# A change to a kernel

A Trainium2 kernel in Tile. Each change is traced through the code before it is run; then its result is given, and at the end why.

## The inputs

From the reference program:

~~~python
kernel_name = 'mk_macaron_d2_jaxref_r4_a1a2ec'
~~~

The reference program's inputs, by name, type and shape:

~~~text
L0_attn_x: float32 [8, 512, 256]
L0_attn_Wv: float32 [256, 256]
L0_attn_Wk: float32 [256, 256]
L0_attn_bk: float32 [256]
L0_attn_Wq: float32 [256, 256]
L0_attn_bq: float32 [256]
L0_attn_Wo: float32 [256, 256]
L0_ffn_w_gate: float32 [704, 256]
L0_ffn_w_up: float32 [704, 256]
L0_ffn_w_down: float32 [256, 704]
L1_attn_wq: float32 [256, 256]
L1_attn_aq: float32 [16, 256]
L1_attn_bq: float32 [256, 16]
L1_attn_wk: float32 [256, 256]
L1_attn_ak: float32 [16, 256]
L1_attn_bk: float32 [256, 16]
L1_attn_wv: float32 [256, 256]
L1_attn_av: float32 [16, 256]
L1_attn_bv: float32 [256, 16]
L1_attn_wo: float32 [256, 256]
L1_attn_ao: float32 [16, 256]
L1_attn_bo: float32 [256, 16]
L1_ffn_gamma_x: float32 [256]
L1_ffn_gamma_slot: float32 [256]
L1_ffn_slot_embeds: float32 [8, 128, 256]
L1_ffn_w1: float32 [256, 1024]
L1_ffn_w2: float32 [1024, 256]
~~~

## The kernel

This version passes the check below. Parts that the changes do not touch are left out, as marked.

~~~python
from contextlib import ExitStack
import numpy as np
import concourse.bacc as bacc
import concourse.bass as bass
import concourse.tile as tile
from concourse import mybir
from concourse._compat import with_exitstack
from concourse.bass_utils import run_bass_kernel_spmd
from concourse.masks import make_identity
FP = mybir.dt.float32
BF = mybir.dt.bfloat16
I32 = mybir.dt.int32
AF = mybir.ActivationFunctionType
ALU = mybir.AluOpType
AX = mybir.AxisListType
PSUM = bass.MemoryType.PSUM
P = 128
D = 256
KD = D // P
S = 512
NT = S // P
FF = 704
FH = FF // 2
NFC = (FF + P - 1) // P
HEADS = 16
HD = D // HEADS
HPT = P // HD
RANK = 16
SLOTS = 1024
NS = SLOTS // P
HID = 1024
NH = HID // P
DECAY = 0.99
LN_EPS = 1e-5
NORM_EPS = 1e-12
QBLK = 16
SHRINK = 1.0 - 2.0**-22
FLOOR = 1.2 * 2.0**22
STEEP = (2.0**22 / 5.7) ** 0.5
WIDE = 5
NARROW = 6
XBUFS = 4
HIDS = 2
SLACK = 0.3
SHARE = {"front": 1.0, "back": 0.9, "experts": 1.15}
BEHIND = 60.0
AFTER = 40.0
class Meter:
    LOADS = {AF.Exp: "exp", AF.Gelu: "gelu", AF.Silu: "silu", AF.Sigmoid: "sigmoid"}
    HOP = 0.12
    BYTES, LANDS = 220e3, 1.4
    RUN = 0.0036
    STRETCH = 3.413
    HOLE = 0.3
    def __init__(self, nc):
        self._nc = nc
        self.at = dict.fromkeys(("PE", "DVE", "ACT", "POOL", "SP"), 0.0)
        self._written, self._used = {}, {}
        self._table, self._mode = None, None
        self.end, self.last = 0.0, None
        self.moved = 0.0
        self.far = set()
        self.stretch, self.worked, self.full = self.STRETCH, 0.0, False
        self.banks = set()
# ... lines 65 to 68 left out
        self.scalar = _Engine(self, "ACT", nc.scalar)
        self.gpsimd = _Engine(self, "POOL", nc.gpsimd)
        self.sync = _Engine(self, "SP", nc.sync)
    def used(self, t):
        return self._used.get(t.tensor.name, 0.0)
    def not_before(self, t, at):
        for k in self._pieces(t):
            self._used[k] = (None, at)
    def _pieces(self, x):
        if x.tensor.name in self.far:
            return [(x.tensor.name, 0)]
        pitch, free = x.ap[0][0], x.ap[1:]
        first = x.offset % pitch if pitch else x.offset
        last = first + sum(s * (n - 1) for s, n in free)
        return [(x.tensor.name, k) for k in range(first // 512, last // 512 + 1)]
    def begins(self, engine, aps):
        at = self.at[engine]
        for x in aps:
            if x is aps[0] and x.tensor.name in self.far:
                continue
            for k in self._pieces(x):
                who, t = self._written.get(k, (engine, 0.0))
                at = max(at, t if who == engine else t + self.HOP)
        for k in self._pieces(aps[0]) if aps[0].tensor.name not in self.far else ():
            who, t = self._used.get(k, (engine, 0.0))
            at = max(at, t if who == engine else t + self.HOP)
        return at
    def emit(self, engine, op, call, args, kwargs):
        aps = [x for x in (*args, *kwargs.values()) if isinstance(x, bass.AP)]
        if engine == "DVE" and self.fill:
            while self.begins(engine, aps) > self.at[engine] + self.HOLE and self.fill():
                pass
        at, cost = self.begins(engine, aps), self.cost(engine, op, args, kwargs, aps)
        if self.shares(engine, op, aps):
            other = self.holds["POOL" if engine == "DVE" else "DVE"]
            for a, b in sorted(other):
                if a < at + cost and at < b:
                    at = b
            other[:] = [x for x in other if x[1] > at - 20.0]
            self.holds[engine].append((at, at + cost))
        cost *= self.slow(at, cost) if engine == "PE" else 1.0
        at += cost
        self.at[engine] = self.end = at
# ... lines 112 to 124 left out
    def shares(self, engine, op, aps):
        if engine == "DVE":
            ins = sum(x.tensor.name not in self.banks for x in aps[1:])
            return ins > 1 or (op == "tensor_scalar" and self.banks.isdisjoint(x.tensor.name for x in aps))
        return engine == "POOL" and len(aps) > 1
    def slow(self, at, cost):
        while at >= self.stretch:
            if self.worked < 0.05 * self.STRETCH:
                self.full = False
            elif self.worked > 0.9 * self.STRETCH:
                self.full = True
            self.stretch, self.worked = self.stretch + self.STRETCH, 0.0
        times = 1.0 if self.full else 2.0
        self.worked += cost * times
        return times
    def flush(self):
        kept, self.kept = self.kept, None
        for x in kept or ():
            self.emit(*x)
    def cost(self, engine, op, args, kwargs, aps):
# ... lines 145 to 174 left out
class _Engine:
    def __init__(self, meter, name, engine):
        self._meter, self._name, self._engine = meter, name, engine
    def __getattr__(self, op):
        call = getattr(self._engine, op)
        def emit(*args, **kwargs):
            m = self._meter
            if self._name == "PE" and m.kept:
                m.flush()
                m.kept = []
            if self._name != "PE" and m.kept is not None:
                m.kept.append((self._name, op, call, args, kwargs))
            else:
                m.emit(self._name, op, call, args, kwargs)
        return emit
class Lane:
    def __init__(self, name):
        self.name = name
        self.units = []
        self.gen = None
        self.banks, self.needs, self.token = "", (), False
        self.later = []
        self.spent = 0.0
        self.places = [0, 1]
        self.slabs, self.narrow, self.held = None, NARROW, None
class Chain:
    def __init__(self, steps, needs=(), places=None, first=False):
        self.steps, self.needs, self.places = list(steps), needs, places
        self.place = None
        self.ready = 0.0
        self.first = first
@with_exitstack
def macaron(ctx: ExitStack, tc: tile.TileContext, a: dict, out: bass.AP):
    nc = Meter(tc.nc)
    B = out.shape[0]
    const = ctx.enter_context(tc.tile_pool(name="const", bufs=1))
    xres = ctx.enter_context(tc.tile_pool(name="xres", bufs=1))
    small = ctx.enter_context(tc.tile_pool(name="small", bufs=6))
    psum = ctx.enter_context(tc.tile_pool(name="psum", bufs=1, space=PSUM))
    slab = ctx.enter_context(tc.tile_pool(name="slab", bufs=1))
    dram = ctx.enter_context(tc.tile_pool(name="dram", bufs=1, space=bass.MemoryType.DRAM))
    ctx.enter_context(tc.manual_schedule())
    W = D + 1
    free = {"p": [(0.0, k) for k in range(3)], "o": [(0.0, k) for k in range(2)]}
    taken, kept = [], {}
    def take(kind, name, shape, keep=False):
        at, slot = free[kind].pop(0)
        t = psum.tile(shape, FP, tag=f"{kind}{slot}", name=name, bufs=1)
        nc.not_before(t, at)
        nc.banks.add(t.tensor.name)
        if keep:
            kept[name] = kind, slot, t
        else:
            taken.append((kind, slot, t))
        return t
    def pair(name):
        return take("p", name, [P, 2, 512])
    def one(name, keep=False):
        return take("o", name, [P, 512], keep)
    def drop(name):
        taken.append(kept.pop(name))
    def settle():
        for kind, slot, t in taken:
            free[kind].append((nc.used(t), slot))
            free[kind].sort()
        taken.clear()
    def wide(lane, name, *shape):
        return shaped(lane.slabs.tile([P, 1104], FP, tag=f"wide_{lane.name}", name=name, bufs=WIDE), shape)
    def narrow(lane, name, *shape):
        return shaped(lane.slabs.tile([P, 512], FP, tag=f"narrow_{lane.name}", name=name, bufs=lane.narrow), shape)
    def shaped(t, shape):
        n = int(np.prod(shape))
        if len(shape) == 1:
            return t[:, :n]
        if len(shape) == 2:
            return t[:, :n].rearrange("p (a b) -> p a b", b=shape[1])
        return t[:, :n].rearrange("p (a b c) -> p a b c", b=shape[1], c=shape[2])
    xs = {}
    def load_x(b):
        xs[b] = xres.tile([P, NT, D], FP, tag="x", name=f"x{b}", bufs=XBUFS)
        nc.sync.dma_start(out=xs[b], in_=a["L0_attn_x"][b].rearrange("(c p) d -> p c d", p=P))
    def store_x(b):
        nc.sync.dma_start(out=out[b].rearrange("(c p) d -> p c d", p=P), in_=xs.pop(b))
    def weight(name, shape, src, pool=const):
        t = pool.tile(shape, FP, tag=name, name=name)
        nc.sync.dma_start(out=t, in_=src)
        return t
    def rows(src):
        return src.rearrange("(c p) d -> p c d", p=P)
    ident = const.tile([P, P], FP, tag="ident", name="ident")
    make_identity(tc.nc, ident)
    identb = const.tile([P, P], BF, tag="identb", name="identb")
    nc.vector.tensor_copy(identb, ident)
    causalb = const.tile([P, 2, P], BF, tag="causalb", name="causalb")
    causalT = const.tile([P, P], FP, tag="causalT", name="causalT")
    for t, pattern, cm in ((causalb, [[0, 2], [-1, P]], 1), (causalT, [[1, P]], -1)):
        nc.gpsimd.memset(t, 0.0)
        nc.gpsimd.affine_select(
            out=t, in_=t, pattern=pattern, compare_op=ALU.is_ge, fill=-1e30, base=0, channel_multiplier=cm
        )
    neghalf = const.tile([P, NS], FP, tag="neghalf", name="neghalf")
    nc.gpsimd.memset(neghalf, -0.5)
    nmx = []
    for u in range(2):
        t = const.tile([P, NT, P], FP, tag=f"nmx{u}", name=f"nmx{u}")
        nc.gpsimd.memset(t, 0.0)
        nmx.append(t)
    def power(src, n, name):
        r = small.tile([P, NS], FP, tag="power", name=name)
        nc.gpsimd.tensor_tensor(out=r[:, :n], in0=src, in1=neghalf[:, :n], op=ALU.pow)
        return r[:, :n]
    ys, numbers = {}, []
    def normalise(lane, b, tiles, unit):
        mixes = unit == "dispatch"
        ys.setdefault(b, {})
        numbers.append(b)
        nm = f"{unit[:3]}_{b}_{len(numbers)}"
        if mixes and not ys[b]:
            ys[b]["all"] = wide(lane, f"y_{nm}", NT, W)
            nc.gpsimd.memset(ys[b]["all"][:, :, D:], 1.0)
        for t in tiles:
            if mixes:
                ys[b][t] = ys[b]["all"][:, t, :D]
            elif unit == "ffn":
                y = narrow(lane, f"y_{nm}_{t}", 2, D)
                ys[b][t], ys[b]["room", t] = y[:, 0, :], y[:, 1, :]
            elif t % 2 == 0:
                y = narrow(lane, f"y_{nm}_{t}", 2, D)
                ys[b][t], ys[b][t + 1] = y[:, 0, :], y[:, 1, :]
        n = len(tiles)
        st = small.tile([P, NT, 6], FP, tag="st", name=f"st_{nm}")
        mv = small.tile([P, NT, 2], FP, tag="mv", name=f"mv_{nm}")
        cs = small.tile([P, NT], FP, tag="cs", name=f"cs_{nm}")
        scale = []
        def moments():
            for k, t in enumerate(tiles):
                nc.vector.bn_stats(out=st[:, k, :], in_=xs[b][:, t, :])
                nc.vector.bn_aggr(out=mv[:, k, :], in_=st[:, k, :])
            nc.vector.tensor_scalar(cs[:, :n], mv[:, :n, 1], LN_EPS, None, ALU.add)
            scale.append(power(cs[:, :n], n, f"rstd_{nm}"))
        def norm():
            rstd = scale.pop()
            nsq = small.tile([P, NT], FP, tag="nsq", name=f"nsq_{nm}")[:, :n]
            nc.vector.tensor_tensor(nsq, rstd, rstd, ALU.mult)
            nc.vector.tensor_tensor(nsq, nsq, mv[:, :n, 1], ALU.mult)
            nc.vector.tensor_scalar(nsq, nsq, float(D), NORM_EPS**2, ALU.mult, ALU.max)
            rn = power(nsq, n, f"rn_{nm}")
            c = small.tile([P, NT], FP, tag="c", name=f"c_{nm}")[:, :n]
            nc.vector.scalar_tensor_tensor(c, rstd, float(D) ** 0.5, rn, ALU.mult, ALU.mult)
            scale.append(c)
        def rows_of_tile(k, t, y):
            nc.vector.tensor_scalar(
                y, xs[b][:, t, :], mv[:, k, 0:1], scale[0][:, k : k + 1], ALU.subtract, ALU.mult
            )
        steps = [(None, moments)] + [(None, norm)] * mixes
        for k, t in enumerate(tiles):
            ys[b].setdefault("tokens", []).append(("y", nm, t))
            steps.append((("y", nm, t), lambda k=k, t=t, y=ys[b][t]: rows_of_tile(k, t, y)))
        lane.later.append(Chain(steps))
    def enter(lane, b, unit):
        yield "", (), None
        for t in range(0, NT, 2):
            normalise(lane, b, (t, t + 1), unit)
    def columns(lane, src, name):
        ps = pair(f"tr_{name}")
        for c in range(NT):
            for d in range(KD):
                nc.tensor.transpose(ps[:, d, c * P : (c + 1) * P], src[c][:, d * P : (d + 1) * P], ident)
        dst = wide(lane, f"yT_{name}", KD, S)
        nc.scalar.copy(dst, ps)
        return dst
    def quantise_steps(v, room, n, name, tiles):
        v3 = v.rearrange("p (n k) -> p n k", k=QBLK)
        big = room.bitcast(BF)
        t = {}
        def largest():
            t["scale"], t["rec"] = tiles(n, name)
            nc.vector.tensor_reduce(t["scale"], v3, AX.X, ALU.max, apply_absolute_value=True)
        def scales():
            nc.vector.tensor_scalar(t["scale"], t["scale"], -1.0 / 6.0, -1e-12, ALU.mult, ALU.min)
            nc.vector.reciprocal(t["rec"], t["scale"])
            nc.vector.tensor_scalar(t["rec"], t["rec"], -SHRINK, None, ALU.mult)
        def times(kind):
            nc.vector.tensor_tensor(v3, v3, t[kind].unsqueeze(2).to_broadcast([P, n, QBLK]), ALU.mult)
        def rounded(op):
            nc.vector.scalar_tensor_tensor(v, big, FLOOR, v, ALU.add, op)
        return [
            largest,
            scales,
            lambda: times("rec"),
            lambda: nc.scalar.activation(big, v, AF.Square, scale=STEEP),
            lambda: rounded(ALU.add),
            lambda: rounded(ALU.subtract),
            lambda: times("scale"),
        ]
    def run(steps):
        for step in steps:
            step()
    BLK = 32
    NB = P // BLK
    def sent(step):
        step.sent = True
        return step
    def through_hbm(turn, dst, n, name):
        t = {}
        def away():
            turn()
            t["d"] = d = dram.tile([P, NB, n], FP, tag=f"d{n}", name=f"d_{name}", bufs=6)
            nc.far.add(d.tensor.name)
            z = dst().rearrange("p (b n) -> p b n", b=NB)
            to = d.rearrange("(b i) a n -> i b a n", b=NB)
            for k in range(NB):
                nc.sync.dma_start(out=to[:, :, k, :], in_=z[BLK * k : BLK * (k + 1)])
        def back():
            nc.sync.dma_start(out=dst(), in_=t["d"].rearrange("p a n -> p (a n)"))
        return [away, sent(back)]
    def blocks(dst, src):
        nc.vector.transpose(dst, src)
    few = const.tile([P, BLK], FP, tag="few", name="few")
    nc.gpsimd.memset(few, 0.0)
    def spread_later(lane, fill_few, n, rows, needs, token, name):
        t = {}
        def away():
            z = small.tile([P, BLK], FP, tag="z", name=f"z_{name}", bufs=2)
            fill_few()
            nc.vector.transpose(z, few)
            t["d"] = d = dram.tile([n, P], FP, tag=f"row{n}", name=f"row_{name}", bufs=6)
            nc.far.add(d.tensor.name)
            for k in range(NB):
                nc.sync.dma_start(out=d[:, BLK * k : BLK * (k + 1)], in_=z[BLK * k : BLK * k + n, :])
        def back():
            row = t["d"].rearrange("(o n) p -> o (n p)", o=1)
            nc.sync.dma_start(out=rows(), in_=row.to_broadcast([P, n * P]))
        lane.later.append(Chain([(None, away), (token, sent(back))], needs, first=True))
    def quantise_later(lane, v, room, n, name, token, needs=()):
        def tiles(n, name):
            return [
                lane.held.tile([P, n], FP, tag=f"{kind}{n}_{lane.name}_{chain.place}", name=f"{kind}_{name}", bufs=1)
                for kind in ("scale", "rec")
            ]
        steps = quantise_steps(v, room, n, name, tiles)
        chain = Chain([(None, step) for step in steps[:-1]] + [(token, steps[-1])], needs, lane.places)
        lane.later.append(chain)
    def project(dst, yT, w, o):
        for d in range(KD):
            nc.tensor.matmul(dst, w[:, d, o * P : (o + 1) * P], yT[:, d, :], start=(d == 0), stop=(d == KD - 1))
    def project_tokens(dst, yT, w, tiles=range(NT)):
        for t in tiles:
            for d in range(KD):
                nc.tensor.matmul(
                    dst[:, t // 2, (t % 2) * D : (t % 2 + 1) * D],
                    yT[:, d, t * P : (t + 1) * P],
                    w[:, d, :],
                    start=(d == 0),
                    stop=(d == KD - 1),
                )
    def tokens(ps):
        return ps.rearrange("p u (c d) -> p (u c) d", c=2)
    w_in = const.tile([P, KD, 2 * FF], FP, tag="w_in", name="w_in")
    w_dn = const.tile([P, NFC, D], FP, tag="w_dn", name="w_dn")
    seT = const.tile([P, KD, SLOTS], FP, tag="seT", name="seT")
    w1g = const.tile([P, KD, HID], FP, tag="w1g", name="w1g")
    Wvo = const.tile([P, KD, D], FP, tag="Wvo", name="Wvo")
    dec = const.tile([P, S], FP, tag="dec", name="dec")
    half = const.tile([P, 2], FP, tag="half", name="half")
    mark = const.tile([P, 2], FP, tag="mark", name="mark")
    unmark = const.tile([P, 2], FP, tag="unmark", name="unmark")
    lora = {n: const.tile([P, KD, D], FP, tag=f"eff{n}", name=f"eff{n}") for n in "qkvo"}
    wt = {}
    def ffn_weights(prep):
        nw = 2 * FF // P
        full, rest = FF // P, FF % P
        gu = prep.tile([P, nw, D], FP, tag="gu", name="gu")
# ... lines 448 to 454 left out
        def room_of(n, name):
            return prep.tile([P, NT * D // 2], FP, tag="e", name=f"e_{name}", bufs=2)[:, : n // 2]
        def in_prep(n, name):
            return [prep.tile([P, n], FP, tag=f"{kind}{n}", name=f"{kind}_{name}") for kind in ("scale", "rec")]
# ... lines 459 to 469 left out
    def other_weights(lane, prep):
        nc.gpsimd.memset(w_dn[FF % P :, NFC - 1, :], 0.0)
        dn = prep.tile([P, KD, FF], FP, tag="dn", name="dn")
        nc.sync.dma_start(out=dn, in_=rows(a["L0_ffn_w_down"]))
        for d in range(KD):
            e = prep.tile([P, FF // 2], FP, tag=f"e{d}", name=f"e_dn_{d}")
# ... lines 476 to 498 left out
        WvT = prep.tile([P, KD, D], FP, tag="WvT", name="WvT")
        ps = one("tr_wv")
# ... lines 501 to 506 left out
        decls = prep.tile([P, NT - 1], FP, tag="decls", name="decls")
# ... lines 508 to 514 left out
        ps = one("wvo")
# ... lines 516 to 551 left out
        gxs = prep.tile([P, KD], FP, tag="gxs", name="gxs")
# ... lines 553 to 555 left out
        ss = prep.tile([P, NS], FP, tag="ss", name="ss")
        sq = prep.tile([P, KD, D], FP, tag="WvT", name="sq")[:, 0, :]
# ... lines 558 to 575 left out
        nm = f"f{tag}_{b}"
        y = ys.pop(b)
        yTs, hs, hTs = {}, {}, {}
        def rows_quantised(t):
            needs = [k for k in y["tokens"] if k[2] == t]
            quantise_later(lane, y[t], y["room", t][:, : D // 2], D // QBLK, f"x_{nm}_{t}", ("x", nm, t), needs)
        def rows_turned(t):
            ps = one(f"tr_{nm}_{t}")
            for d in range(KD):
                nc.tensor.transpose(ps[:, d * P : (d + 1) * P], y[t][:, d * P : (d + 1) * P], ident)
            yTs[t] = y["room", t].rearrange("p (d t) -> p d t", d=KD)
            nc.scalar.copy(yTs[t], ps[:, : KD * P].rearrange("p (d t) -> p d t", d=KD))
# ... lines 588 to 606 left out
        def hidden_turned(t):
            h = hs.pop(t).rearrange("p u n -> p (u n)")
            ps = pair(f"hTp_{nm}_{t}")
            for f in range(NFC):
                nc.tensor.transpose(ps[:, f // 4, (f % 4) * P : (f % 4 + 1) * P], h[:, f * P : (f + 1) * P], ident)
            hTs[t] = hT = wide(lane, f"hT_{nm}_{t}", NFC, P)
            nc.scalar.copy(hT, ps.rearrange("p u (c t) -> p (u c) t", c=4)[:, :NFC, :])
        def down(t):
            hT = hTs.pop(t)
            ps = one(f"dn_{nm}_{t}")
            for f in range(NFC):
                nc.tensor.matmul(ps[:, :D], hT[:, f, :], w_dn[:, f, :], start=(f == 0), stop=(f == NFC - 1))
            xv = xs[b][:, t, :]
            nc.vector.scalar_tensor_tensor(xv, ps[:, :D], 0.5, xv, ALU.mult, ALU.add)
            if after:
                normalise(lane, b, (t,), after)
# ... lines 623 to 640 left out
        nm = f"r_{b}"
        y = ys.pop(b)
        yield "p", tuple(y["tokens"]), ("yT", nm)
        yT = columns(lane, y, nm)
# ... lines 645 to 654 left out
        ps = pair(f"v_{nm}")
# ... lines 656 to 696 left out
    NQ = 4
    QS = SLOTS // NQ
    begun, slotted, drained, mixed = [], set(), set(), set()
    held = {}
    def dispatch(lane, b, tag, ep):
        nm = f"m{tag}_{b}"
# ... lines 703 to 705 left out
        yT = columns(lane, y, nm)
        lg = ep[f"lg{begun.index((b, tag)) % 2}"].tile([P, NS, S], FP, tag="lg", name=f"lg_{nm}")
        smax = small.tile([P, NS], FP, tag="smax", name=f"smax_{nm}", bufs=2)
        sums = small.tile([P, NS], FP, tag="sums", name=f"sums_{nm}", bufs=2)
        most = small.tile([P, NT], FP, tag="most", name=f"most_{nm}", bufs=2)
        eds, later, rb = {}, {}, {}
        def weights(h):
            def one_tile(j):
                jj = j % NT
                if jj == 0:
                    for g in range(2):
                        eds[h, g] = wide(lane, f"ed_{nm}_{h}_{g}", 2 * S)
                e = narrow(lane, f"e_{nm}_{j}", S)
                nc.scalar.activation(
                    e, lg[:, j, :], AF.Exp, bias=smax[:, j : j + 1], accum_out=sums[:, j : j + 1]
                )
                later[j] = e
            def turn(j):
                e = later.pop(j)
                for g in range(2):
                    v = eds[h, g].rearrange("p (b i n j) -> p n i b j", b=NB, i=2, n=NT)
                    blocks(v[:, j % NT], e[:, g * 2 * P : (g + 1) * 2 * P].rearrange("p (i b t) -> p i b t", i=2, b=NB))
            steps = []
            for j in range(h * NT, (h + 1) * NT):
                steps += [(None, lambda j=j: one_tile(j)), (None, lambda j=j: turn(j))]
            ways = [through_hbm(lambda: None, lambda g=g: eds[h, g], 2 * NT * BLK, f"ed_{nm}_{h}_{g}") for g in range(2)]
            last = steps.pop()[1]
            def all_away():
                last()
                for w in ways:
                    w[0]()
            steps.append((("away", nm, h), all_away))
            needs = (("lt", nm, 2 * h), ("lt", nm, 2 * h + 1))
            lane.later.append(Chain(steps, needs, first=True))
            for g in range(2):
                lane.later.append(Chain([(("ed", nm, h, g), ways[g][1])], (("away", nm, h),)))
            def room():
                if h not in rb:
                    rb[h] = narrow(lane, f"rb_{nm}_{h}", S)
                return rb[h]
            def over():
                nc.vector.reciprocal(few[:, :NT], sums[:, h * NT : (h + 1) * NT])
            spread_later(lane, over, NT, room, (("away", nm, h),), ("rb", nm, h), f"rb_{nm}_{h}")
# ... lines 749 to 764 left out
        def highest(j):
            if j == 1:
                top.append(narrow(lane, f"top_{nm}", S))
            nc.vector.tensor_tensor(top[0], lg[:, 0, :] if j == 1 else top[0], lg[:, j, :], ALU.max)
# ... lines 769 to 775 left out
        ps = one(f"nm_{nm}")
# ... lines 777 to 782 left out
        def room_tm():
            if not tms:
                tms.append(narrow(lane, f"tm_{nm}", S))
            return tms[0]
        def mosts():
            nc.vector.tensor_copy(few[:, :NT], most)
        spread_later(lane, mosts, NT, room_tm, (("most", nm),), ("nm", nm), f"nm_{nm}")
        def less(j):
            hs = lg[:, j : j + 2, :]
            nc.vector.tensor_tensor(hs, hs, tms[0].unsqueeze(1).to_broadcast([P, 2, S]), ALU.add)
        def combine(j):
            hs = lg[:, j : j + 2, :]
            nc.scalar.activation(hs, hs, AF.Exp)
        lane.later.append(
            Chain(
                [(None, lambda j=j: less(j)) for j in range(0, NS, 2)]
                + [(("cw", nm) if j == NS - 2 else None, lambda j=j: combine(j)) for j in range(0, NS, 2)],
                (("nm", nm), ("away", nm, 0), ("away", nm, 1)),
            )
        )
        slTs = {}
        def slots(h, d):
            ps = one(f"sl_{nm}_{h}_{d}")
            for i in range(NT):
                nc.tensor.matmul(
                    ps,
                    y["all"][:, i, d * P : (d + 1) * P],
                    eds[h, i // 2].rearrange("p (a i n j) -> p i n a j", a=NB, i=2, n=NT)[:, i % 2],
                    start=(i == 0),
                    stop=(i == NT - 1),
                )
            if d == 0:
                slTs[h] = ep["slT"].tile([P, KD, S], FP, tag="slT", name=f"slT_{nm}_{h}", bufs=2)
            nc.vector.tensor_tensor(slTs[h][:, d, :], ps, rb[h], ALU.mult)
        while begun.index((b, tag)) and begun[begun.index((b, tag)) - 1] not in drained:
            yield None, (), None
        for h in range(2):
# ... lines 820 to 822 left out
        held[b, tag] = slTs, lg
        slotted.add((b, tag))
    def experts(lane, b, tag, ep):
        nm = f"e{tag}_{b}"
        slTs, lg = held.pop((b, tag))
        proc = ep["proc"].tile([P, NS, W], FP, tag="proc", name=f"proc_{nm}")
        nc.gpsimd.memset(proc[:, :, D:], 2.0)
        for q in range(NQ):
            hids = []
            for m in range(NH // 4):
                yield "p", tuple(("slT", b, tag, q // 2, d) for d in range(KD)), ("h", nm, q, m)
                ps = pair(f"h_{nm}_{q}_{m}")
                for c in range(4):
# ... lines 836 to 843 left out
                hid = ep["hid"].tile([P, 4, QS], FP, tag="hid", name=f"hid_{nm}_{q}_{m}", bufs=HIDS)
                nc.scalar.activation(hid, ps.rearrange("p u (c n) -> p (u c) n", c=2), AF.Gelu)
                hids.append(hid)
            if q == NQ - 1:
                drained.add((b, tag))
            yield "o", (("h", nm, q, 0), ("h", nm, q, 1)), ("p", nm, q)
            ps = one(f"p_{nm}_{q}")
            for n in range(NH):
                for c in range(2):
                    nc.tensor.matmul(
                        ps[:, c * D : (c + 1) * D],
                        hids[n // 4][:, n % 4, c * P : (c + 1) * P],
                        wt["2"][:, n, :],
                        start=(n == 0 and c == 0),
                        stop=(n == NH - 1 and c == 1),
                    )
            nc.scalar.copy(proc[:, 2 * q : 2 * q + 2, :D], ps.rearrange("p (c d) -> p c d", c=2))
        for i in range(NT):
            yield "o", tuple(("p", nm, q) for q in range(NQ)) + (("cw", f"m{tag}_{b}"),), None
            po = one(f"mo_{nm}_{i}")
            for j in range(NS):
                nc.tensor.matmul(
                    po[:, :W], lg[:, j, i * P : (i + 1) * P], proc[:, j, :], start=(j == 0), stop=(j == NS - 1)
                )
            rs = small.tile([P, 1], FP, tag="rsc", name=f"rs_{nm}_{i}")
            nc.vector.reciprocal(rs, po[:, D:W])
            xv = xs[b][:, i, :]
            nc.vector.scalar_tensor_tensor(xv, po[:, :D], rs, xv, ALU.mult, ALU.add)
        mixed.add((b, tag))
        if tag == 2:
            store_x(b)
    NG = HPT // 2
    VW = HD + 1
    def attention(lane, b, after):
        nm = f"a_{b}"
        y = ys.pop(b)
        va = wide(lane, f"va_{nm}", NT * HEADS * VW + 16)
        nc.gpsimd.memset(va, 1.0)
        yield "p", tuple(y["tokens"]), ("yT", nm)
        yT = columns(lane, y, nm)
        qv, kv = {}, {}
        def qk(o):
            ps = pair(f"qk_{nm}_{o}")
            project(ps[:, 0, :], yT, lora["q"], o)
            project(ps[:, 1, :], yT, lora["k"], o)
            for u in range(2):
                q_ = narrow(lane, f"qv_{nm}_{o}_{u}", S)
                k_ = narrow(lane, f"kv_{nm}_{o}_{u}", S)
                nc.scalar.activation(k_, ps[:, 1, :], AF.Identity, scale=unmark[:, u : u + 1], bias=mark[:, u : u + 1])
                nc.vector.tensor_scalar(q_, ps[:, 0, :], half[:, u : u + 1], None, ALU.mult)
                qv[2 * o + u], kv[2 * o + u] = q_, k_
        yield "p", (("yT", nm),), ("qk", nm, 0)
        qk(0)
        yield "p", (("yT", nm),), ("v", nm)
        ps = pair(f"v_{nm}")
        project_tokens(ps, yT, lora["v"])
        for u in range(2):
            for c in range(2):
                nc.scalar.copy(
                    va[:, (2 * u + c) * HEADS * VW : (2 * u + c + 1) * HEADS * VW].rearrange("p (h e) -> p h e", e=VW)[
                        :, :, :HD
                    ],
                    ps[:, u, c * D : (c + 1) * D].rearrange("p (h e) -> p h e", e=HD),
                )
        cx = wide(lane, f"cx_{nm}", NT, D)
        def rows_of(r):
            return slice(32 * r, 32 * (r + 1))
        by_query = (((0, 0), (2, P)), ((3, 0),), ((1, 0),))
        by_key = (((0, 0),), ((1, 0), (3, S - P)), ((2, 0),))
        NK = len(by_key)
        def four(name, lhs, rhs, parts, mask, between=lambda: None):
            ps = [pair(f"{name}_{g}") for g in range(2)]
            bank = [ps[r // 2][:, r % 2, :] for r in range(NG)]
            for k, (ls, rs, to, _) in enumerate(parts):
                for r in range(NG):
                    nc.tensor.matmul(
                        bank[r][:, to], lhs[rows_of(r), ls], rhs[rows_of(r), rs], start=(k == 0), stop=mask is None and k == len(parts) - 1
                    )
            between()
            if mask is None:
                return ps
            first, n = parts[0][3], len(parts)
            for r in range(NG):
                if n == 1:
                    at, m = bank[r][:, first : first + P], mask[:, 0, :]
                else:
                    step = (parts[1][3] - first) // P
                    at, m = bank[r].rearrange("p (c k) -> p c k", k=P)[:, first // P :: step, :], mask
                nc.tensor.matmul(at, identb, m, start=False, stop=True)
            return ps
        def masked(ps, starts, by):
            for c in starts:
                own = ps[:, :, c : c + P]
                nc.vector.tensor_tensor(own, own, by.unsqueeze(1).to_broadcast([P, 2, P]), ALU.add)
        def largest(n, k):
            u = n % 2
            parts = []
            for i, c in by_query[k]:
                w = (i + 1) * P
                parts.append((slice(i * P, w), slice(0, w), slice(c, c + w), c + w - P))
            ps = four(f"s_{nm}_{n}_{k}", qv[n], kv[n], parts, causalb)
            for g in range(2):
                for i, c in by_query[k]:
                    cols = nmx[u][:, i, :].rearrange("p (r f) -> p r f", f=32)
                    nc.vector.tensor_reduce(
                        cols[:, 2 * g : 2 * g + 2, HD * (1 - u)],
                        ps[g][:, :, c : c + (i + 1) * P],
                        AX.X,
                        ALU.max,
                        negate=True,
                    )
        def lower(n):
            ps = one(f"mx_{nm}_{n}")
            for i in range(NT):
                nc.tensor.transpose(ps[:, i * P : (i + 1) * P], nmx[n % 2][:, i, :], ident)
            nc.vector.tensor_tensor(qv[n], qv[n], ps, ALU.add)
        def weights(n, k, between=lambda: None):
            parts, end = [], 0
            for j, c in by_key[k]:
                end = c + S - j * P
                parts.append((slice(j * P, (j + 1) * P), slice(j * P, S), slice(c, end), c))
            return four(f"st_{nm}_{n}_{k}", kv[n], qv[n], parts, None, between), end
        def exponentials(n, k, ps, end):
            pT = []
            for g in range(2):
                t = wide(lane, f"pT_{nm}_{n}_{k}_{g}", 2, S)
                masked(ps[g], [c for _, c in by_key[k]], causalT)
                nc.scalar.activation(t[:, :, :end], ps[g][:, :, :end], AF.Exp)
                pT.append(t)
            return pT
        def values(n, k, pc, pT):
            o, u = divmod(n, 2)
            for j, c in by_key[k]:
                for r in range(NG):
                    at = (j * HEADS + o * HPT + 2 * r + u) * VW
                    nc.tensor.matmul(
                        pc[rows_of(r), j * P :],
                        va[:, at : at + 32],
                        pT[r // 2][:, r % 2, c : c + S - j * P],
                        start=(j == 0),
                        stop=(k == NK - 1),
                    )
        def tokens_again(n, ctxT):
            o, u = divmod(n, 2)
            ps = one(f"ct_{nm}_{n}")
            for i in range(NT):
                nc.tensor.transpose(ps[:, i * P : (i + 1) * P], ctxT[:, i * P : (i + 1) * P], ident)
            p4 = ps.rearrange("p (i r f) -> p i r f", i=NT, f=32)
            rs = small.tile([P, NT, NG], FP, tag="rs16", name=f"rs_{nm}_{n}")
            nc.vector.reciprocal(rs, p4[:, :, :, HD])
            for i in range(NT):
                nc.vector.tensor_tensor(
                    cx[:, i, o * P : (o + 1) * P].rearrange("p (r v e) -> p v r e", v=2, e=HD)[:, u],
                    p4[:, i, :, :HD],
                    rs[:, i, :].unsqueeze(2).to_broadcast([P, NG, HD]),
                    ALU.mult,
                )
        N = 2 * KD
        for k in range(NK):
            yield "pp", (("qk", nm, 0),), ("s", nm, 0, k)
            largest(0, k)
        yield "o", tuple(("s", nm, 0, k) for k in range(NK)), ("q", nm, 0)
        lower(0)
        ctxT = None
        for n in range(N):
            if ctxT is not None:
                yield "o", (("ctx", nm, n - 1),), ("cx", nm, n - 1)
                tokens_again(n - 1, ctxT)
            for k in range(NK):
                if k == 0:
                    yield "ppo", (("q", nm, n), ("v", nm)), ("st", nm, n, k)
                    ps, end = weights(n, k)
                    pc = one(f"c_{nm}_{n}", keep=True)
                else:
                    yield "pp", (("q", nm, n), ("st", nm, n, k - 1)), ("st", nm, n, k)
                    ps, end = weights(n, k, lambda: values(n, k - 1, pc, pT))
                pT = exponentials(n, k, ps, end)
                if n == 1 and k == 0:
                    yield "p", (("yT", nm),), ("qk", nm, 1)
                    qk(1)
                if n + 1 < N:
                    yield "pp", (("qk", nm, (n + 1) // 2),), ("s", nm, n + 1, k)
                    largest(n + 1, k)
            yield "", (("st", nm, n, NK - 1), ("v", nm)), ("ctx", nm, n)
            values(n, NK - 1, pc, pT)
            ctxT = narrow(lane, f"ctx_{nm}_{n}", S)
            nc.scalar.copy(ctxT, pc)
            drop(f"c_{nm}_{n}")
            if n + 1 < N:
                yield "o", tuple(("s", nm, n + 1, k) for k in range(NK)), ("q", nm, n + 1)
                lower(n + 1)
        yield "o", (("ctx", nm, N - 1),), ("cx", nm, N - 1)
        tokens_again(N - 1, ctxT)
        yield "p", tuple(("cx", nm, n) for n in range(N)), ("cxT", nm)
        cxT = columns(lane, [cx[:, t, :] for t in range(NT)], f"cx_{nm}")
        for g in range(NT // 2):
            yield "o", (("cxT", nm),), None
            ps = one(f"o_{nm}_{g}")
            for t in (2 * g, 2 * g + 1):
                for d in range(KD):
                    nc.tensor.matmul(
                        ps[:, (t % 2) * D : (t % 2 + 1) * D],
                        cxT[:, d, t * P : (t + 1) * P],
                        lora["o"][:, d, :],
                        start=(d == 0),
                        stop=(d == KD - 1),
                    )
            xv = xs[b][:, 2 * g : 2 * g + 2, :]
            nc.vector.tensor_tensor(xv, xv, ps.rearrange("p (c d) -> p c d", c=2), ALU.add)
            normalise(lane, b, (2 * g, 2 * g + 1), after)
    done = {}
    def go(lane, chain):
        if chain.places is not None and chain.place is None:
            chain.place = chain.places.pop(0)
        token, step = chain.steps.pop(0)
        step()
        chain.ready = nc.end + (nc.HOP if nc.last != "DVE" else 0.0)
        if token:
            done[token] = nc.end
        if not chain.steps:
            lane.later.remove(chain)
            if chain.places is not None:
                chain.places.append(chain.place)
    def is_sent(chain):
        return getattr(chain.steps[0][1], "sent", False)
    def since(chain):
        if any(t not in done for t in chain.needs):
            return None
        return max([chain.ready] + [done[t] for t in chain.needs])
    def put_off(by):
        found = []
        for lane in lanes:
            for chain in sorted(lane.later, key=lambda c: not c.first):
                free_place = chain.places is None or chain.place is not None or chain.places
                at = since(chain)
                if not is_sent(chain) and at is not None and at <= by and free_place:
                    found.append((lane, chain))
                    break
        return min(found, key=lambda x: (not x[1].first, x[0].spent), default=None)
    def to_send():
        found = [
            (since(chain), n, lane, chain)
            for n, lane in enumerate(lanes)
            for chain in lane.later
            if is_sent(chain) and since(chain) is not None
        ]
        return min(found, key=lambda x: x[:2], default=(float("inf"), 0, None, None))
    def fill():
        found = put_off(nc.at["DVE"])
        if found:
            nc.fill = None
            go(*found)
            nc.fill = fill
        return bool(found)
    def advance(lane):
        while True:
            if lane.gen is None:
                if not lane.units or not lane.units[0][0]():
                    return False
                lane.gen = lane.units.pop(0)[1](lane)
            if lane.token is not False:
                return True
            nxt = next(lane.gen, None)
            if nxt is None:
                lane.gen = None
                continue
            lane.banks, lane.needs, token = nxt
            if lane.banks is None:
                return False
            lane.token = token
            return True
    def begins(lane):
        at = 0.0
        for kind in "po":
# ... lines 1118 to 1120 left out
            if n:
                at = max(at, free[kind][n - 1][0])
        for t in lane.needs:
            if t not in done:
                return None
            at = max(at, done[t])
        return at + nc.HOP
    def emit(lane):
        busy = nc.at["PE"]
        token, lane.token = lane.token, False
        late, lane.later, nc.kept = lane.later, [], []
        nxt = next(lane.gen, None)
        late, lane.later = lane.later, late
        nc.fill = fill
        nc.flush()
        nc.fill = None
        lane.later += late
        if token:
            done[token] = nc.end
        lane.spent += (nc.at["PE"] - busy) / SHARE[lane.name]
        settle()
        if nxt is None:
            lane.gen = None
        else:
            lane.banks, lane.needs, lane.token = nxt
            if lane.banks is None:
                lane.token = False
    def drive(until=lambda: False):
# ... lines 1149 to 1185 left out
    def always():
        return True
    def loading(b):
        def unit(lane):
            yield "", (), None
            load_x(b)
        return unit
    def front(b):
        return [
            (always, lambda lane: enter(lane, b, "ffn")),
            (always, lambda lane: ffn(lane, b, 0, "retention")),
            (always, lambda lane: retention(lane, b, "ffn")),
            (always, lambda lane: ffn(lane, b, 2, "dispatch")),
            (room_to_mix, lambda lane: dispatch(lane, b, 1, ep)),
        ]
    def back(b):
        return [
            (lambda: (b, 1) in mixed, lambda lane: enter(lane, b, "attention")),
            (always, lambda lane: attention(lane, b, "dispatch")),
            (room_to_mix, lambda lane: dispatch(lane, b, 2, ep)),
        ]
    def room_to_mix():
        return len(begun) < len(mixed) + 2 and f"lg{len(begun) % 2}" in ep
    ep = {}
    lanes = [Lane(name) for name in SHARE]
    for lane, b in zip(lanes, range(2)):
        lane.slabs, lane.held = slab, small
        lane.units = front(b)
    lanes[1].spent = BEHIND
    with tc.tile_pool(name="prep", bufs=1) as prep:
# ... lines 1216 to 1219 left out
    ep["lg0"] = ep["slT"] = ctx.enter_context(tc.tile_pool(name="mix", bufs=1))
    with tc.tile_pool(name="early", bufs=1) as early:
# ... lines 1222 to 1229 left out
    ep["lg1"] = ep["hid"] = ep["proc"] = ctx.enter_context(tc.tile_pool(name="experts", bufs=1))
# ... lines 1231 to 1242 left out
_TRANSPOSED = [f"L1_attn_{m}{n}" for m in "wb" for n in "qkvo"]
def _constants():
    t = np.arange(P, dtype=np.float64)
    ahead = t[None, :] - t[:, None]
    own = np.arange(P)[:, None] // HD == np.arange(HPT)[None, :]
    return {
        "decay_T": np.where(ahead >= 0, DECAY ** np.maximum(ahead, 0), 0.0),
        "decay_first": np.broadcast_to(DECAY**t, (P, P)),
        "decay_last": (DECAY ** (P - 1 - t) * DECAY)[:, None],
        "head_mask": np.where(own, HD**-0.5, 0.0),
    }
def kernel(**inputs):
# ... lines 1255 to 1261 left out
    args = {
        name: nc.dram_tensor(f"in_{name}", v.shape, mybir.dt.from_np(v.dtype), kind="ExternalInput").ap()
        for name, v in arrays.items()
    }
    out = nc.dram_tensor("out_0", inputs["L0_attn_x"].shape, FP, kind="ExternalOutput").ap()
# ... lines 1267 to 1271 left out
~~~

## The check

Each version is built for the chip and then run in the instruction-level simulator with its race detector on. The run must end, and the outputs must be finite and agree with the reference within bounds. A version can fail by a data race, a semaphore race, a deadlock, NaN or inf, wrong values, a read of memory that it has not written, or a refusal by the build. The simulator fills memory that was never written with NaN and refuses most reads of bytes that still belong to an earlier tile. Tile gives a tile its slot at its first write; tiles of one tag take their slots in the order in which the code first writes them, while other ready work may be reordered; a deadlock over slots is found when the kernel is built. The race detector takes semaphore waits and drains, with what follows from them, as order. Queue order serves between TensorE's matmuls and transposes, except in the row-tile case below; on another engine it does not order a compute instruction's write after an earlier compute instruction's read, whatever the distance. It also counts as data races, when nothing orders them, two engines on one PSUM bank and 32-partition quadrant, reads included; two matmuls from different row tiles of one tiling mode into one bank and quadrant; and two Pool instructions in which different Q7 cores both read or both write the same 16 partitions, the cores being counted from each operand's start partition. A wait on an engine's compute instruction covers its earlier compute instructions. Most reads of SBUF or PSUM bytes last written under another tensor's name are refused, padding included.

## Change 1, to the kernel above

~~~diff
--- before.py
+++ after.py
@@ -38,7 +38,7 @@
 FLOOR = 1.2 * 2.0**22
 STEEP = (2.0**22 / 5.7) ** 0.5
 WIDE = 5
-NARROW = 6
+NARROW = 7
 XBUFS = 4
 HIDS = 2
 SLACK = 0.3
@@ -274,11 +274,6 @@
         )
     neghalf = const.tile([P, NS], FP, tag="neghalf", name="neghalf")
     nc.gpsimd.memset(neghalf, -0.5)
-    nmx = []
-    for u in range(2):
-        t = const.tile([P, NT, P], FP, tag=f"nmx{u}", name=f"nmx{u}")
-        nc.gpsimd.memset(t, 0.0)
-        nmx.append(t)
     def power(src, n, name):
         r = small.tile([P, NS], FP, tag="power", name=name)
         nc.gpsimd.tensor_tensor(out=r[:, :n], in0=src, in1=neghalf[:, :n], op=ALU.pow)
@@ -881,7 +876,7 @@
         nc.gpsimd.memset(va, 1.0)
         yield "p", tuple(y["tokens"]), ("yT", nm)
         yT = columns(lane, y, nm)
-        qv, kv = {}, {}
+        qv, kv, nmx = {}, {}, {}
         def qk(o):
             ps = pair(f"qk_{nm}_{o}")
             project(ps[:, 0, :], yT, lora["q"], o)
@@ -905,7 +900,7 @@
                     ],
                     ps[:, u, c * D : (c + 1) * D].rearrange("p (h e) -> p h e", e=HD),
                 )
-        cx = wide(lane, f"cx_{nm}", NT, D)
+        cx = wide(lane, f"cx_{nm}", KD, S)
         def rows_of(r):
             return slice(32 * r, 32 * (r + 1))
         by_query = (((0, 0), (2, P)), ((3, 0),), ((1, 0),))
@@ -936,27 +931,38 @@
                 own = ps[:, :, c : c + P]
                 nc.vector.tensor_tensor(own, own, by.unsqueeze(1).to_broadcast([P, 2, P]), ALU.add)
         def largest(n, k):
-            u = n % 2
             parts = []
+            if k == 0:
+                nmx[n] = small.tile([P, BLK], FP, tag="nmx", name=f"nmx_{nm}_{n}")
+                nc.gpsimd.memset(nmx[n], 0.0)
             for i, c in by_query[k]:
                 w = (i + 1) * P
                 parts.append((slice(i * P, w), slice(0, w), slice(c, c + w), c + w - P))
             ps = four(f"s_{nm}_{n}_{k}", qv[n], kv[n], parts, causalb)
             for g in range(2):
                 for i, c in by_query[k]:
-                    cols = nmx[u][:, i, :].rearrange("p (r f) -> p r f", f=32)
                     nc.vector.tensor_reduce(
-                        cols[:, 2 * g : 2 * g + 2, HD * (1 - u)],
+                        nmx[n][:, : NG * NT].rearrange("p (r i) -> p r i", i=NT)[:, 2 * g : 2 * g + 2, i],
                         ps[g][:, :, c : c + (i + 1) * P],
                         AX.X,
                         ALU.max,
                         negate=True,
                     )
         def lower(n):
-            ps = one(f"mx_{nm}_{n}")
-            for i in range(NT):
-                nc.tensor.transpose(ps[:, i * P : (i + 1) * P], nmx[n % 2][:, i, :], ident)
-            nc.vector.tensor_tensor(qv[n], qv[n], ps, ALU.add)
+            t = {}
+            def away():
+                z = small.tile([P, BLK], FP, tag="z", name=f"z_mx_{nm}_{n}", bufs=2)
+                nc.vector.transpose(z, nmx.pop(n))
+                t["d"] = d = dram.tile([NG * NT, P], FP, tag="rows", name=f"mx_{nm}_{n}", bufs=6)
+                nc.far.add(d.tensor.name)
+                for k in range(NB):
+                    nc.sync.dma_start(out=d[:, BLK * k : BLK * (k + 1)], in_=z[BLK * k : BLK * k + NG * NT, :])
+            def back():
+                nc.sync.dma_start(
+                    out=qv[n][HD * (1 - n % 2) :: 32, :], in_=t["d"].rearrange("(r i) p -> r (i p)", i=NT)
+                )
+            needs = tuple(("s", nm, n, k) for k in range(NK))
+            lane.later.append(Chain([(None, away), (("q", nm, n), sent(back))], needs, first=True))
         def weights(n, k, between=lambda: None):
             parts, end = [], 0
             for j, c in by_key[k]:
@@ -983,32 +989,35 @@
                         start=(j == 0),
                         stop=(k == NK - 1),
                     )
-        def tokens_again(n, ctxT):
+        cxT = []
+        def divided(n, z):
             o, u = divmod(n, 2)
-            ps = one(f"ct_{nm}_{n}")
-            for i in range(NT):
-                nc.tensor.transpose(ps[:, i * P : (i + 1) * P], ctxT[:, i * P : (i + 1) * P], ident)
-            p4 = ps.rearrange("p (i r f) -> p i r f", i=NT, f=32)
-            rs = small.tile([P, NT, NG], FP, tag="rs16", name=f"rs_{nm}_{n}")
-            nc.vector.reciprocal(rs, p4[:, :, :, HD])
-            for i in range(NT):
-                nc.vector.tensor_tensor(
-                    cx[:, i, o * P : (o + 1) * P].rearrange("p (r v e) -> p v r e", v=2, e=HD)[:, u],
-                    p4[:, i, :, :HD],
-                    rs[:, i, :].unsqueeze(2).to_broadcast([P, NG, HD]),
-                    ALU.mult,
-                )
+            z3 = z.rearrange("p (b f) -> p b f", f=BLK)
+            rs = small.tile([P, S // BLK], FP, tag="rs16", name=f"rs_{nm}_{n}")
+            nc.vector.reciprocal(rs, z3[:, :, HD])
+            nc.vector.tensor_tensor(
+                cx[:, o, :].rearrange("p (b f) -> p b f", f=BLK)[:, :, HD * u : HD * (u + 1)],
+                z3[:, :, :HD],
+                rs.unsqueeze(2).to_broadcast([P, S // BLK, HD]),
+                ALU.mult,
+            )
+        def back_again(o):
+            if not cxT:
+                cxT.append(wide(lane, f"cxT_{nm}", KD, S))
+            nc.vector.transpose(cxT[0][:, o, :], cx[:, o, :])
+        def divide_later(n, z):
+            steps = [(("z", nm, n), lambda: divided(n, z))]
+            if n % 2:
+                steps.append((("cx", nm, n // 2), lambda: back_again(n // 2)))
+            lane.later.append(Chain(steps))
         N = 2 * KD
         for k in range(NK):
             yield "pp", (("qk", nm, 0),), ("s", nm, 0, k)
             largest(0, k)
-        yield "o", tuple(("s", nm, 0, k) for k in range(NK)), ("q", nm, 0)
         lower(0)
-        ctxT = None
+        yield "pp", (("qk", nm, 0),), ("s", nm, 1, 0)
+        largest(1, 0)
         for n in range(N):
-            if ctxT is not None:
-                yield "o", (("ctx", nm, n - 1),), ("cx", nm, n - 1)
-                tokens_again(n - 1, ctxT)
             for k in range(NK):
                 if k == 0:
                     yield "ppo", (("q", nm, n), ("v", nm)), ("st", nm, n, k)
@@ -1018,32 +1027,31 @@
                     yield "pp", (("q", nm, n), ("st", nm, n, k - 1)), ("st", nm, n, k)
                     ps, end = weights(n, k, lambda: values(n, k - 1, pc, pT))
                 pT = exponentials(n, k, ps, end)
-                if n == 1 and k == 0:
-                    yield "p", (("yT", nm),), ("qk", nm, 1)
-                    qk(1)
-                if n + 1 < N:
-                    yield "pp", (("qk", nm, (n + 1) // 2),), ("s", nm, n + 1, k)
-                    largest(n + 1, k)
+                m, l = n + 1 + (k + 1) // NK, (k + 1) % NK
+                if m < N and (n or l):
+                    yield "pp", (("qk", nm, m // 2),), ("s", nm, m, l)
+                    largest(m, l)
+                    if l == NK - 1:
+                        lower(m)
             yield "", (("st", nm, n, NK - 1), ("v", nm)), ("ctx", nm, n)
             values(n, NK - 1, pc, pT)
-            ctxT = narrow(lane, f"ctx_{nm}_{n}", S)
-            nc.scalar.copy(ctxT, pc)
+            z = narrow(lane, f"z_{nm}_{n}", S)
+            nc.vector.transpose(z, pc)
+            divide_later(n, z)
             drop(f"c_{nm}_{n}")
-            if n + 1 < N:
-                yield "o", tuple(("s", nm, n + 1, k) for k in range(NK)), ("q", nm, n + 1)
-                lower(n + 1)
-        yield "o", (("ctx", nm, N - 1),), ("cx", nm, N - 1)
-        tokens_again(N - 1, ctxT)
-        yield "p", tuple(("cx", nm, n) for n in range(N)), ("cxT", nm)
-        cxT = columns(lane, [cx[:, t, :] for t in range(NT)], f"cx_{nm}")
+            if n == 0:
+                yield "p", (("yT", nm),), ("qk", nm, 1)
+                qk(1)
+                yield "pp", (("qk", nm, 1),), ("s", nm, 2, 0)
+                largest(2, 0)
         for g in range(NT // 2):
-            yield "o", (("cxT", nm),), None
+            yield "o", tuple(("cx", nm, o) for o in range(KD)), None
             ps = one(f"o_{nm}_{g}")
             for t in (2 * g, 2 * g + 1):
                 for d in range(KD):
                     nc.tensor.matmul(
                         ps[:, (t % 2) * D : (t % 2 + 1) * D],
-                        cxT[:, d, t * P : (t + 1) * P],
+                        cxT[0][:, d, t * P : (t + 1) * P],
                         lora["o"][:, d, :],
                         start=(d == 0),
                         stop=(d == KD - 1),
~~~

### Trace

1. The hunks, in order.
 - The two const `nmx{u}` tiles and their memsets go.
 - `nmx` becomes a dict inside `attention`.
 - `cx` is now [P,KD,S] instead of [P,NT,D]: 1024 fp32 either way.
 - `largest` allocates a `small` tile `nmx` [P,32], memsets it, and reduces into column r*NT+i.
 - `lower` becomes a deferred chain: DVE transpose, four DMAs to a DRAM tile `rows`, one DMA back into four rows of `qv[n]`. The `mx` PSUM bank is dropped.
 - `tokens_again` becomes `divided` and `back_again`, also deferred.
 - The main loop issues `largest` further ahead; `qk(1)` moves to the end of n=0.
 - `z` from `nc.vector.transpose(z, pc)` replaces `ctxT`.
 - The final projection reads `cxT[0]` and needs `("cx", nm, 0)` and `("cx", nm, 1)`.

2. Space. Two narrow lanes gain 2×2048 = 4096 bytes per partition. The removed const tiles were 2×4×128×4 = 4096. New are 6×128 = 768 bytes for `nmx`; `rs16` stays 16 floats. The total cannot be formed (prep, early and some pools are left out). Net growth is small.

3. Does `largest` run once for each (m,l)? HPT=8, NG=4, NK=3, N=4. Before the loop: (0,0..2), `lower(0)`, (1,0). n=0: k=0 gives (1,1); k=1 gives (1,2) and `lower(1)`; k=2 gives m=2,l=0 with `n or l` false, so it is skipped. After `qk(1)` comes (2,0). n=1: (2,1), (2,2) with `lower(2)`, (3,0). n=2: (3,1), (3,2) with `lower(3)`; then m=4 fails. n=3: nothing. Each pair occurs once, and `qk(1)` precedes any use of qv[2] or qv[3].

4. Is `nmx` written before it is read? The memset covers all 32 columns at k=0; the reductions fill 16 columns r*4+i, for r=2g,2g+1. The Pool memset and DVE writes are ordered by Tile. `away` needs all three `s` tokens. A lane holds about two such tiles (m and m+1), against six buffers.

5. Does the round trip land in the right place? DVE transposes 32×32 blocks, as the Trainium skill's page on the Vector engine says, so z[32k+c, t] = nmx[32k+t, c]. DMA k stores z rows 32k..32k+15 to d[:, 32k:32k+32], giving d[c, p], c=r*4+i. The view `(r i) p -> r (i p)` is [4,512]. Destination `HD*(1-n%2)::32` is rows 16,48,80,112 for even n and 0,32,64,96 for odd n: [4,512]. The old code put column 32r+HD(1-u) on that same row. The partition step sits in dim 0, where a DMA takes its partition per the Trainium skill's DMA page; the one-row rule on the SBUF page concerns compute operands.

6. The old code added to `qv`; the new one overwrites. Does anything get lost? q_ is `ps * half[:, u]`, whose lines are left out. With `mark` feeding those rows of k, a nonzero q there would have entered the first scores of the passing kernel. Those rows likely hold 0, and 0+x equals x.

7. Can `weights(n)` read qv before the DMA, or can the DMA overtake `largest`? `weights` yields on `("q", nm, n)`, a token set in `go` when `back` is emitted. `back` follows `away`, which needs the `s` tokens, so program order is largest, DMA, weights. Tile turns these accesses into waits. `_pieces` computes an odd piece for the stepped AP, but that feeds only the timing model. No race.

8. The new output layout. `pc` rows 32r+f hold head 2r+u: values at f<16, denominator at f=16. j=0 writes all 512 columns on every row group, so no unwritten PSUM is read. The transpose source is fp32 PSUM and the output SBUF, legal for VectorE. z[32r+t, 32b+f] follows; `z3[:, :, HD]` is the denominator per token. `divided` writes cx columns 32b+16u+e, and `back_again` yields cxT row 32r+16u+e at column 32b+t, which is head 2r+u, element e. That is the row order `lora["o"]` expects.

9. Could `back_again(0)` read cx before `divided(0)`? The chains have no needs. They are appended in n order, `put_off` sorts stably and takes the first eligible one, and chain 0 has readiness 0.0. It therefore precedes chain 1. Chain 1 itself runs `divided(1)` first. The same holds for 2 and 3. `drive` is partly unseen, but the printed picker keeps this order. The projection waits for both `cx` tokens.

10. Can a chain run before the `z` write it reads? In `emit`, `late` holds the new chains aside until after `nc.flush()`. The transpose is therefore emitted first. `drop` only queues the bank; `settle` follows the flush, so its reuse sees the read.

11. Narrow slots, supposing every divide is put off. At `qk(1)`: k1, q1, z0 and four new tiles make 7, with k0,q0 finished by weights(0,2). That needs exactly `NARROW = 7`. At z1: z0, four q/k, z1 = 6, since k1 and q1 are done. At z2: z0, z1, z2, k3, q3 = 5. At z3: four. No cycle, even with maximal deferral.

12. Wide slots, five. Before `qk(1)`: va, yT, cx, two pT = 5. After it yT is released; cxT is first written after `divided(1)`, which follows `qk(1)`: va, cx, cxT, two pT = 5. Each new pT pair follows the `values` that read the last pair. Assigning strictly by rotation cannot be the rule, as va already outlives many pT tiles in the base.

13. PSUM: `pc` keeps one of two `o` banks; `lower` and `tokens_again` no longer take one. `pp` needs two of three pairs, as before. Less pressure, no new cycle. The shared `z` tag with two buffers is read by DMAs emitted in the same `away`.

14. Neighbours on DVE: the new `divided` operands z3 and rs both start at partition 0, so the two-input quadrant hazard does not arise. Reciprocal, multiply and transpose depend on one another through tiles, which Tile tracks and waits on.

15. Weighing: no fault was found. The riskiest access is the strided DMA into `qv[n]`, closed by the `("q", nm, n)` token with Tile's dependency; next come the exact slot counts, closed by step 11 and step 12. Remaining doubt lies in the unformed space total and the unseen `drive`. The forecast is a pass.

Verdict before the run: it passes the check (chance of passing: 77 in 100).

### Result

The version passed the check. It also gave the right result on a Trainium2 chip.

## Why change 1 passed

A near version deadlocked:

~~~text
DeadlockException: Deadlock detected!
Tile kv_a_0_1_1_3378 (needed by I-3395, InstActivation from kernel.py::124) is waiting for a slot of tag 'narrow_back' of pool 'slab' (bufs=6); all of that tag's slots are held by kv_a_0_0_0_3090, kv_a_0_0_1_3092, kv_a_0_1_0_3376, qv_a_0_0_0_3089, qv_a_0_0_1_3091, qv_a_0_1_0_3375.
If the tiles on a line above must be live at the same time, raise bufs= for their tag or give some of them another tag.
  line 1274, in kernel: with tile.TileContext(nc) as tc:
~~~

From that version to this one (the hunks that bear on the fault; 3 others are left out):

~~~diff
--- before.py
+++ after.py
@@ -39,5 +39,5 @@
 STEEP = (2.0**22 / 5.7) ** 0.5
 WIDE = 5
-NARROW = 6
+NARROW = 7
 XBUFS = 4
 HIDS = 2
@@ -1029,9 +1028,6 @@
                     ps, end = weights(n, k, lambda: values(n, k - 1, pc, pT))
                 pT = exponentials(n, k, ps, end)
-                if n == 0 and k == 1:
-                    yield "p", (("yT", nm),), ("qk", nm, 1)
-                    qk(1)
                 m, l = n + 1 + (k + 1) // NK, (k + 1) % NK
-                if m < N:
+                if m < N and (n or l):
                     yield "pp", (("qk", nm, m // 2),), ("s", nm, m, l)
                     largest(m, l)
@@ -1044,4 +1040,9 @@
             divide_later(n, z)
             drop(f"c_{nm}_{n}")
+            if n == 0:
+                yield "p", (("yT", nm),), ("qk", nm, 1)
+                qk(1)
+                yield "pp", (("qk", nm, 1),), ("s", nm, 2, 0)
+                largest(2, 0)
         for g in range(NT // 2):
             yield "o", tuple(("cx", nm, o) for o in range(KD)), None
~~~

The likeliest break was the slots of `narrow_back`. In the near version `qk(1)` ran at `if n == 0 and k == 1:`, before the `weights(0, 2)` that still reads `kv[0]` and `qv[0]`; `kv[1]` and `qv[1]` serve the next n. Four old plus four new tiles need 8 slots, and there were 6. The message lists exactly that: four `_0_*` tiles, then `kv_a_0_1_0` and `qv_a_0_1_0`, with `kv_a_0_1_1` waiting. That the pending `weights(0, 2)` kept the first pair held is likely, since the message names holders only. By the code, seven slots at the old place would still be one short (not run).

This version moves `qk(1)` behind `values(n, NK - 1, pc, pT)`. Then `kv[0]` and `qv[0]` are finished, and `kv[1]`, `qv[1]`, a still undivided `z` and four new tiles make 7, which `NARROW = 7` just holds. `if m < N and (n or l):` keeps `largest(2, 0)` behind the move. `cx` sits in a wide slot, as it did before the change, so the divided rows do not enter that count.

The deciding rule comes from the message together with the code: tiles that must be live at once need that many slots of their tag.

The trace in hindsight. Step 11 decided it: its counts of 7, 6, 5 and 4 narrow slots recount correctly, and the near version's deadlock concerns the same tag. Step 6 infers that the overwritten rows of `qv` held zero, because the lines setting `half` and `mark` are left out; steps 7 and 9 lean on `drive`, whose whole body is left out (step 9 calls it only partly unseen); step 2 could not form the space total. The pass shows that the build found space and a schedule without deadlock, and that the values agree with the reference; the chip run gave the right result too.

To carry over. When a change lets a kernel run further ahead, count the live tiles of each tag at the new place of every allocation, including tiles whose last reader is emitted later and tiles whose reader is deferred, and compare with `bufs`.
